# A change to a kernel

A Trainium2 kernel in raw Bass. Each change is traced through the code before it is run; then its result is given, and at the end why.

## The inputs

From the reference program:

~~~python
kernel_name = 'mk_cond_resid_d4_seqx_r4_557a2e'
~~~

The reference program's inputs, by name, type and shape:

~~~text
x: float32 [8, 256, 256]
itok_B_0_2: int32 [8]
fside_Bx8_0: float32 [8, 8]
condB_sharedgateprob: float32 [8]
itok_B_0_8: int32 [8]
itok_B_0_7: int32 [8]
L0_cond_expert_wi: float32 [4, 256, 1024]
L0_cond_expert_wo: float32 [4, 1024, 256]
L0_cond_share_wi: float32 [3, 256, 1024]
L0_cond_share_wo: float32 [3, 1024, 256]
L0_cond_gate_vecs: float32 [3, 4]
L0_cond_gate_w1: float32 [1024, 256]
L0_cond_gate_w2: float32 [256, 4]
L1_cond_Wg: float32 [8, 256, 1024]
L1_cond_Wu: float32 [8, 256, 1024]
L1_cond_Wd: float32 [8, 1024, 256]
L1_cond_Sg: float32 [256, 1024]
L1_cond_Su: float32 [256, 1024]
L1_cond_Sd: float32 [1024, 256]
L2_cond_W1: float32 [10, 256, 64]
L2_cond_b1: float32 [10, 64]
L2_cond_W2: float32 [10, 64, 256]
L2_cond_b2: float32 [10, 256]
L2_cond_gamma: float32 [10, 256]
L2_cond_beta: float32 [10, 256]
L3_cond_weight: float32 [8, 256, 256]
L3_cond_bias: float32 [8, 256]
~~~

## The kernel

This version passes the check below. Parts that the changes do not touch are left out, as marked.

~~~python
import concourse.bass as bass
from concourse import mybir
from contextlib import ExitStack
B, S, D, F = 8, 256, 256, 1024
P = 128
DT = D // P
FT = F // P
NB = 4
BLK = B * S // NB
NSH = 3
NE1 = 9
A2 = 64
CH = 1024
RAW = 4
L0_JOBS = [("shared", 0), ("expert", 0), ("shared", 1), ("expert", 1), ("shared", 2), ("expert", 2), ("expert", 3)]
NJ = len(L0_JOBS)
L0_STEPS = NJ * FT
L0_ALL = NB * L0_STEPS
EX_STEPS = 4 * FT
EX_CH = EX_STEPS // 2
SUMS = [0, 1, 0, 1, 0, 1, 0]
# ... lines 22 to 34 stand in the diff
    q = (k + 1) // 2
    if k == 0 or (k % 2 == 1) != (q % 4 == 0):
        return None
    if first and q == 5 or last_block and q in (9, EX_CH):
        return None
    return q
def local_step(k):
    return FT * job_of_expert(k // FT) + k % FT
# ... lines 43 to 55 left out
def build(nc, xT_d, sh_d, ex_d, l1_d, types_d, types_row_d, gvec_d, gw1_d, gw2_d, prob_d, sgate_d, w1_d, w2_d, b1_d, cols_d, w3_d, bias_d, ident_d, out_d):
# ... lines 57 to 60 left out
    def place(name, shape, dt, over=None, skip=0):
# ... lines 62 to 64 left out
        if over is None:
            at = top[0]
            top[0] += (n + 31) // 32 * 32
        else:
            at = where[over] + skip
# ... lines 70 to 72 left out
    W = place("weights", [P, 6, 2, FT * D], f32r)
# ... lines 74 to 77 left out
    xh = place("x_hi", [P, DT, B * S], f32r)
    xl = place("x_lo", [P, DT, B * S], f32r)
    acc = place("shared_sums", [P, NSH, DT, BLK], f32)
    hid = place("hidden", [P, 2, 2, BLK], f32r)
    gw1 = place("gate_w1", [P, 8, D], f32)
    gw2 = place("gate_w2", [P, 2, 4], f32)
    ones = place("ones", [P, P], f32)
    types = place("types", [P, B], i32)
    typesf = place("types_f", [P, B], f32)
    idx = place("idx", [1, 3, B], i32)
    gvec = place("gate_vecs", [P, 3, 4], f32)
# ... lines 89 to 92 left out
    prob = place("prob", [P, B, NE1 - 1], f32)
    sg = place("shared_gate", [P, B], f32)
    omg = place("one_minus_gate", [P, B], f32)
    coef = place("l1_coef", [P, NE1, B], f32)
# ... lines 97 to 103 left out
    mhalf = place("minus_half", [P, 4], f32)
# ... lines 105 to 109 left out
    diag = place("rstd_diag", [P, 4, P], f32, over="shared_sums", skip=4 * B * D)
# ... lines 111 to 113 left out
    b1 = place("l2_b1", [A2, B], f32, over="shared_sums", skip=4 * B * D + 26 * P)
    var = place("variance", [P, 4], f32, over="shared_sums", skip=4 * B * D + 27 * P)
    rstd = place("rstd", [P, 4], f32, over="shared_sums", skip=4 * B * D + 28 * P)
    w1r = place("l2_w1", [P, B, 2, DT * A2], f32r, over="gate_w1")
    y = place("y", [P, DT, BLK], f32, over="raw")
    sq = place("squares", [P, DT, BLK], f32, over="raw", skip=4096)
    ru = place("l2_hidden", [A2, BLK], f32, over="raw", skip=8192)
    u = place("l2_hidden_r", [A2, 2, BLK], f32r, over="raw", skip=10240)
    w3 = W[:, 3:5].rearrange("p s h n -> p (s h n)").rearrange("p (b h n) -> p b h n", b=B, h=2)
    w2 = W[0:A2, 5].rearrange("p h n -> p (h n)").rearrange("p (b h n) -> p b h n", b=B, h=2)
    ctx = ExitStack()
    with ctx:
        def bank(name, n):
            return ctx.enter_context(nc.psum_tensor(name, [P, n, 512], f32))
        def sem(name):
            return ctx.enter_context(nc.semaphore(name))
        up_ps = bank("up", 4)
# ... lines 131 to 136 stand in the diff
        softp = sem("softp")
        softe = sem("softe")
        w_hi, w_lo = sem("w_hi"), sem("w_lo")
        exin_hi, exin_lo = sem("exin_hi"), sem("exin_lo")
        exout_hi, exout_lo = sem("exout_hi"), sem("exout_lo")
        up_done, down_done = sem("up_done"), sem("down_done")
        hid_hi, hid_lo = sem("hid_hi"), sem("hid_lo")
        sum_taken = sem("sum_taken")
        silu_done, gated_done = sem("silu_done"), sem("gated_done")
        gate_part, gate_up, gate_prod, gate_logits = sem("gate_part"), sem("gate_up"), sem("gate_prod"), sem("gate_logits")
        gate_shift, gate_exp = sem("gate_shift"), sem("gate_exp")
# ... lines 148 to 158 stand in the diff
            return sums[1 if last_e else (job + 1) % 2]
        def gate_ps(tb):
            return sums[0 if isinstance(tb, int) and tb == NB else 1]
        def ex_slot(n):
            return slice(n // 2 % 2 * S, (n // 2 % 2 + 1) * S)
        def last_steps(step, hooks):
            for T in range(40):
                job = T // FT
                step(T, *LAST_JOBS[job])
                for h in hooks.get(T, []):
                    h()
        def placed(stages):
            hooks = {}
            for name in STAGES:
                for u in range(len(WHEN)):
                    if name in stages:
                        hooks.setdefault(WHEN[u][name], []).append((u, STAGES.index(name), stages[name]))
            return {T: [lambda f=f, u=u: f(u) for u, _, f in sorted(v, key=lambda c: c[:2])] for T, v in hooks.items()}
        def unit(u):
            t, n = LAST_JOBS[u]
            return t // S, n // S, t, t % BLK, n
# ... lines 180 to 185 left out
        n_small2 = 3 * B + 1
        @block.sync
        def _(sp):
            def chunk_free(key, more=0):
# ... lines 190 to 193 left out
                if kind == "plain":
                    sp.wait_ge(w_lo, n + 1 + more)
# ... lines 196 to 198 left out
            def load_plain(o, src):
                key = ("plain", o)
                chunk_free(key)
                sp.dma_start(raw[:, raw_slot(key)], src).then_inc(raw_full[raw_slot(key)], 16)
# ... lines 203 to 208 left out
            def load_expert(tb, q, t, fixed=None):
                base = q if fixed is None else q + EX_CH * fixed
# ... lines 211 to 242 left out
            with sp.Fori(0, 4) as i:
                for r in range(12):
# ... lines 245 to 249 left out
                    sp.wait_ge(w_lo, PLAIN0 + 6 + r - 3 + i * 12)
# ... lines 251 to 253 left out
            sp.wait_ge(x_mixed, NB)
            sp.dma_start(ident[:], ident_d).then_inc(small_full, 16)
            for b in range(B):
# ... lines 257 to 261 left out
                sp.dma_start(raw[0:A2, s, 640:896], w2_d[langs[b]]).then_inc(raw_full[s], 16)
                sp.dma_start(cols[:, b], cols_d[langs[b]]).then_inc(small_full, 16)
                sp.dma_start(b1[:, b:b + 1], b1_d[langs[b]]).then_inc(small_full, 16)
                sp.dma_start(biasb[:, b], bias_d[subjs[b]].to_broadcast([P, D])).then_inc(small_full, 16)
# ... lines 266 to 273 left out
        def _(pe):
# ... lines 275 to 278 left out
            def x_block(tb, dt, half, n, t):
                lo = tb * BLK + half * S
                sl = slice(lo, lo + n) if isinstance(tb, int) else bass.ds(lo, n)
                return t[:, dt, sl]
            def l0_up(tb, n, first):
                job, f = L0_JOBS[n // FT], n % FT
# ... lines 285 to 293 stand in the diff
                if job[0] == "shared":
                    N, half = BLK, 0
                    wt = lambda hl, dt: W[:, 2 * job[1], hl, f * D + dt * P:f * D + (dt + 1) * P]
                else:
                    N, half = S, job[1] // 2
                    q = (FT * job[1] + f) // 2
                    if f % 2 == 0:
# ... lines 301 to 306 stand in the diff
                last.then_inc(up_done, 1)
            def l0_down(tb, n, first):
                jj, f = n // FT, n % FT
                job = L0_JOBS[jj]
                step = tb * L0_STEPS + n
                pe.wait_ge(hid_lo, step + 1)
                if f == 0:
                    before = [i for i in range(jj) if SUMS[i] == SUMS[jj]]
                    if before:
                        pe.wait_ge(sum_taken, NJ * tb + before[-1] + 1)
                    elif not first:
                        back = [i for i in range(NJ) if SUMS[i] == SUMS[jj]][-1]
                        pe.wait_ge(sum_taken, NJ * tb - NJ + back + 1)
# ... lines 320 to 322 left out
                if job[0] == "shared":
                    N = BLK
                    if first and f % 4 == 0:
                        pe.wait_ge(w_lo, 1 + 4 * job[1] + 2 * (f // 4) + 2)
                    wt = lambda hl, dt: W[:, 2 * job[1] + 1, hl, f * D + dt * P:f * D + (dt + 1) * P]
                else:
                    N = S
# ... lines 330 to 332 left out
                    wt = lambda hl, dt: exout[:, q % 2, hl, f % 2 * D + dt * P:f % 2 * D + (dt + 1) * P]
# ... lines 334 to 362 left out
            def l1_up(e, par, n, tok, N):
# ... lines 364 to 368 left out
                if n in (0, 4):
                    pe.wait_ge(w_lo, PLAIN0 + 6 * e + 3 * (f // 4) + 2)
                if isinstance(e, int) and e == 0 and f == 0:
                    pe.wait_ge(x_lo, n // FT + 1)
                for m in range(2):
                    ps = up_ps[:, 2 * m + f % 2, :] if N == BLK else up_ps[:, f % 2, m * S:(m + 1) * S]
                    for dt in range(DT):
                        c = slice(f * D + dt * P, f * D + (dt + 1) * P)
                        last = product(ps, W[:, 3 * par + m, 0, c], W[:, 3 * par + m, 1, c],
                                       xh[:, dt, tok:tok + N], xl[:, dt, tok:tok + N], dt == 0, dt == DT - 1)
                last.then_inc(up_done, 1)
            def l1_down(e, par, n, N):
                pe.wait_ge(hid_lo, L0_ALL + e * L1_STEPS + n + 1)
                job, f = n // FT, n % FT
                last_e = isinstance(e, int) and e == NE1 - 1
# ... lines 384 to 390 stand in the diff
                    c = slice(f * D + dt * P, f * D + (dt + 1) * P)
                    last = product(l1_sum(job, last_e)[:, dt, 0:N], W[:, 3 * par + 2, 0, c], W[:, 3 * par + 2, 1, c],
                                   hid[:, f % 2, 0, 0:N], hid[:, f % 2, 1, 0:N], f == 0, f == FT - 1)
                last.then_inc(down_done, 1)
            def l1_expert(e, par, first=False):
                for n in range(L1_STEPS):
                    l1_up(e, par, n, n // FT * BLK, BLK)
# ... lines 398 to 401 left out
                    else:
                        l0_down(NB - 1, L0_STEPS + n - 2, False)
                    if first and n == 3:
                        gate_first(NB)
                    if first and n == 4:
# ... lines 407 to 413 stand in the diff
                if i == 4:
                    pe.wait_ge(out_ready, 3)
                for b in range(b0, b0 + nb):
# ... lines 417 to 422 stand in the diff
            def l2_down_stage(i):
                b0, nb, t0, c0, n = unit(i)
                pe.wait_ge(l2_hid, i + 1)
                for b in range(b0, b0 + nb):
                    c = slice(b % 2 * S, (b % 2 + 1) * S)
                    for dt in range(DT):
                        m = slice(dt * P, (dt + 1) * P)
                        last = product(unit_ps[i][:, dt, c], w2[:, b, 0, m], w2[:, b, 1, m], u[:, 0, c], u[:, 1, c], True, True)
                last.then_inc(l2_down, 1)
            def mean_stage(i):
                b0, nb, t0, c0, n = unit(i)
                pe.wait_ge(y_done, i + 1)
                for dt in range(DT):
                    last = pe.matmul(unit_ps[i][:, 0, c0:c0 + n], ones[:], y[:, dt, c0:c0 + n], start=dt == 0, stop=dt == DT - 1)
                last.then_inc(mean_done, 1)
            def var_stage(i):
                b0, nb, t0, c0, n = unit(i)
                pe.wait_ge(sq_done, i + 1)
                for q in range(c0 // P, (c0 + n) // P):
                    for dt in range(DT):
                        last = pe.matmul(unit_ps[i][:, 1, q:q + 1], sq[:, dt, q * P:(q + 1) * P], ones[:, 0:1],
                                         start=dt == 0, stop=dt == DT - 1)
                last.then_inc(var_done, 1)
            def rstd_stage(i):
                b0, nb, t0, c0, n = unit(i)
                pe.wait_ge(diag_done, i + 1)
# ... lines 449 to 463 stand in the diff
                                  skip_group_check=True)
                        pe.matmul(out[:, dt * P:(dt + 1) * P], xl[:, dt, t], identr[:], start=False, stop=False,
                                  skip_group_check=True)
                        last = pe.matmul(out, xl[:, dt, t], w3[:, b, 0, c], start=False, stop=dt == DT - 1)
                last.then_inc(l3_done, 1)
            l0_block(0, first=True)
            with pe.Fori(1, NB - 1) as tb:
                l0_block(tb)
            l0_block(NB - 1)
            l1_expert(0, 0, first=True)
            l1_expert(1, 1)
            with pe.Fori(1, 4) as i:
# ... lines 476 to 482 stand in the diff
                    l1_down(NE1 - 2, 1, L1_STEPS + T - 2, BLK)
                else:
                    l1_down(NE1 - 1, 0, T - 2, LAST_JOBS[(T - 2) // FT][1])
            last_steps(last_step, hooks)
            for T in range(40, 60):
                if T < 42:
                    l1_down(NE1 - 1, 0, T - 2, S)
                for h in hooks.get(T, []):
                    h()
        @block.scalar
        def _(act):
            A = nc.scalar.activation
            def plain_hi(o, dst, more=0, fills=0):
                key = ("plain", o)
                act.wait_ge(raw_full[raw_slot(key)], raw_fill(key) + fills)
                src = raw[:, raw_slot(key)]
                if len(dst.shape) == 3:
                    src = src.rearrange("p (d n) -> p d n", d=DT)
                A(dst, src, ACT.Copy).then_inc(w_hi, 1)
# ... lines 502 to 507 left out
            def expert_hi(ring, part, s, q, tb, loop):
# ... lines 509 to 512 left out
                A(ring[:, q % 2, 0], raw[:, raw_slot(key), part * 512:(part + 1) * 512], ACT.Copy).then_inc(s, 1)
# ... lines 514 to 519 left out
            def mixed_hi(tb):
# ... lines 521 to 523 left out
                A(xh[:, :, sl], x[:, :, sl], ACT.Copy).then_inc(x_hi, 1)
            def gate_exps(tb):
                act.wait_ge(gate_shift, tb)
                A(gexp[:].rearrange("p b c -> p (b c)"), gexp[:].rearrange("p b c -> p (b c)"), ACT.Exp).then_inc(gate_exp, 1)
            def l0_block(tb, hooks, first=False, last_block=False):
                loop = not isinstance(tb, int)
                for n in range(L0_STEPS):
                    kind, j = L0_JOBS[n // FT]
                    N = BLK if kind == "shared" else S
                    step = L0_STEPS * tb + n
                    act.wait_ge(up_done, step + 1)
# ... lines 535 to 538 left out
                    c = slice(0, BLK) if kind == "shared" else ex_slot(n)
                    A(hid[:, n % 2, 0, c], up_ps[:, n % 4, 0:N], ACT.Relu).then_inc(hid_hi, 1)
                    k = FT * j + n % FT
# ... lines 542 to 546 left out
                        exout_hook(exout_at(k, first, last_block), tb, loop)
                    if not first and n == 4:
                        gate_exps(tb)
                    if not first and n == 4 * FT:
# ... lines 551 to 562 stand in the diff
            hooks[6] = [lambda: expert_hi(exin, 0, exin_hi, 0, 0, False), lambda: expert_hi(exout, 1, exout_hi, 0, 0, False)]
            hooks[7] = [lambda: expert_hi(exin, 0, exin_hi, 1, 0, False)]
            for i in range(5):
                hooks[16 + i] = [lambda i=i: shared_hi(8 + i)]
# ... lines 567 to 571 left out
            with act.Fori(1, NB - 1) as tb:
# ... lines 573 to 575 left out
            hooks = {FT * 4 + 2 + r: [lambda r=r: l1_weights_hi(0, r, 0)] for r in range(6)}
            hooks[FT * 4 + 2].insert(0, lambda: exout_hook(9, NB - 1, False))
            l0_block(NB - 1, hooks, last_block=True)
            def l1_step(e, n, N):
                t, f = e * L1_STEPS + n, n % FT
                act.wait_ge(up_done, L0_ALL + t + 1)
                if not (isinstance(e, int) and t < 2):
                    act.wait_ge(gated_done, t - 1)
                A(sil[:, f % 2, 0:N], up_ps[:, f % 2, 0:N], ACT.Silu).then_inc(silu_done, 1)
                act.wait_ge(gated_done, t + 1)
                act.wait_ge(down_done, L0_ALL + t - 1)
                A(hid[:, f % 2, 0, 0:N], gat[:, f % 2, 0:N], ACT.Copy).then_inc(hid_hi, 1)
            def l1_expert(e, hooks, first=False):
                for n in range(L1_STEPS):
# ... lines 590 to 596 stand in the diff
            def next_weights(e, par, base, i):
                return {4 * (r + 1): [lambda r=r: l1_weights_hi(base + 1, r, 1 - par, 0, 0 if i is None else 48 * (i - 1))]
                        for r in range(6)}
            l1_expert(0, next_weights(0, 0, 0, None), first=True)
# ... lines 601 to 604 left out
            def late_hi(b):
                key = ("plain", PLAIN0 + 6 * NE1 + b)
                s = raw_slot(key)
                before = sum(1 for bb in range(b) if raw_slot(("plain", PLAIN0 + 6 * NE1 + bb)) == s)
                act.wait_ge(raw_full[s], raw_fill(key) + 32 * (before + 1))
# ... lines 610 to 631 stand in the diff
            for T in range(40, 60):
                for h in hooks.get(T, []):
                    h()
        @block.gpsimd
        def _(pool):
            def lo_part(dst, src, hi):
                return nc.gpsimd.tensor_tensor(dst, src, hi.bitcast(f32), ALU.subtract)
# ... lines 639 to 641 left out
                pool.wait_ge(exin_hi, q + EX_CH * tb + 1)
                lo_part(exin[:, q % 2, 1], raw[:, s, 0:512], exin[:, q % 2, 0]).then_inc(exin_lo, 1)
            def mixed_lo(tb):
                pool.wait_ge(x_hi, tb)
# ... lines 646 to 651 stand in the diff
                for q in range(2, EX_CH + 2):
                    if q == 10:
                        mixed_lo(tb)
                    expert_lo(q, tb, True)
            for q in range(2, EX_CH):
                if q == 10:
                    mixed_lo(NB - 1)
                expert_lo(q, NB - 1, False)
            mixed_lo(NB)
            pool.wait_ge(consts, 1)
            for i in range(len(LAST_JOBS)):
                b0, nb, t0, c0, n = unit(i)
                q = slice(c0 // P, (c0 + n) // P)
                pool.wait_ge(var_eps, i + 1)
                nc.gpsimd.tensor_tensor(rstd[:, q], var[:, q], mhalf[:, q], ALU.pow).then_inc(rstd_done, 1)
        @block.vector
        def _(dve):
            V = nc.vector
            n_chain = [0]
            def linked(ins):
                ins.then_inc(chain, 1)
                n_chain[0] = n_chain[0] + 1
                dve.wait_ge(chain, n_chain[0])
            def plain_lo(o, dst, hi, more=0):
                key = ("plain", o)
                dve.wait_ge(w_hi, o + 1 + more)
                src = raw[:, raw_slot(key)]
                if len(dst.shape) == 3:
                    src = src.rearrange("p (d n) -> p d n", d=DT)
                V.tensor_tensor(dst, src, hi.bitcast(f32), ALU.subtract).then_inc(w_lo, 1)
# ... lines 682 to 693 left out
            def constants():
                dve.wait_ge(const_full, 16 * SMALL)
# ... lines 696 to 700 left out
                V.tensor_tensor(coef[:, 0:NE1 - 1, :], prob[:].rearrange("p b e -> p e b"),
                                omg[:].rearrange("p (o b) -> p o b", o=1).to_broadcast([P, NE1 - 1, B]), ALU.mult)
                V.tensor_copy(coef[:, NE1 - 1, :], sg[:]).then_inc(consts, 1)
            def expert_weights():
                dve.wait_ge(softe, 1)
                linked(V.tensor_reduce(gmax[:], gp[:], AX.X, ALU.add))
                linked(V.reciprocal(gmax[:], gmax[:]))
                linked(V.tensor_tensor(gp[:], gp[:], gmax[:].rearrange("p (t o) -> p t o", o=1).to_broadcast([P, 3, 4]),
                                       ALU.mult))
                for t in range(3):
                    dst = wab if t == 0 else wtmp
                    for s in range(2):
                        last = V.tensor_scalar(dst[:, s], typesf[:], float(t), gp[:, t, t + s:t + s + 1],
                                               ALU.is_equal, ALU.mult)
                    linked(last)
# ... lines 716 to 722 stand in the diff
                kind, j = L0_JOBS[jj]
                pair = sums[SUMS[jj]]
                dve.wait_ge(down_done, L0_STEPS * tb + FT * (jj + 1))
                if kind == "shared":
                    V.tensor_copy(acc[:, j], pair[:]).then_inc(sum_taken, 1)
                    return
                b, s = j // 2, j % 2
                if s == 1:
                    dve.wait_ge(sum_taken, NJ * tb + jj)
                p = tb * BLK + b * S
                dyn = not isinstance(tb, int)
                ex = x[:, :, bass.ds(p, S)] if dyn else x[:, :, p:p + S]
                w = wab[:, s, bass.ds(tb * 2 + b, 1)] if dyn else wab[:, s, 2 * tb + b:2 * tb + b + 1]
                if s == 0:
                    V.tensor_scalar(ex, pair[:, :, 0:S], w, None, ALU.mult).then_inc(sum_taken, 1)
                else:
                    V.scalar_tensor_tensor(ex, pair[:, :, 0:S], w, ex, ALU.mult, ALU.add).then_inc(sum_taken, 1)
# ... lines 740 to 776 left out
            def mix(tb, part, b):
                p = (tb - 1) * BLK + b * S
                sl = slice(p, p + S) if isinstance(tb, int) else bass.ds(p, S)
                xb = x[:, :, sl]
                if part == "experts":
                    ins = V.scalar_tensor_tensor(xb, xb, g[:, b, 0:1], xh[:, :, sl].bitcast(f32), ALU.mult, ALU.add)
                elif part == "lo":
                    ins = V.tensor_tensor(xb, xb, xl[:, :, sl].bitcast(f32), ALU.add)
                else:
                    ins = V.scalar_tensor_tensor(xb, acc[:, part, :, b * S:(b + 1) * S], g[:, b, part + 1:part + 2], xb,
                                                 ALU.mult, ALU.add)
                if part != NSH - 1:
                    linked(ins)
                elif b == 1:
                    ins.then_inc(x_mixed, 1)
            MIX_LATER = {16: ("lo", 0), 18: ("lo", 1), 19: (1, 0), 20: (1, 1), 21: (2, 0), 22: (2, 1)}
            def gate_hooks(tb, n):
                if n in (1, 2):
                    if n == 1:
                        dve.wait_ge(sum_taken, NJ * tb)
# ... lines 797 to 799 left out
                if n == 4:
                    gate_shifted(tb)
                if n == 5:
                    gate_probs(tb)
# ... lines 804 to 811 stand in the diff
                loop = not isinstance(tb, int)
                for n in range(L0_STEPS):
                    jj = n // FT
                    kind, j = L0_JOBS[jj]
                    N = BLK if kind == "shared" else S
                    if n == 1 and not first:
                        l0_take(tb - 1, NJ - 1)
                    dve.wait_ge(hid_hi, L0_STEPS * tb + n + 1)
                    c = slice(0, BLK) if kind == "shared" else ex_slot(n)
                    V.scalar_tensor_tensor(hid[:, n % 2, 1, c], up_ps[:, n % 4, 0:N], 0.0,
                                           hid[:, n % 2, 0, c].bitcast(f32), ALU.max, ALU.subtract).then_inc(hid_lo, 1)
                    if n % FT == 1 and jj:
# ... lines 824 to 826 left out
                    if n in PARTIAL_AT:
                        if n == 33:
                            dve.wait_ge(gw1_full, 16)
                        if n == 43:
                            dve.wait_ge(sum_taken, NJ * tb + 5)
# ... lines 832 to 853 left out
            c0 = n_chain[0]
            with dve.Fori(1, NB - 1) as tb:
                n_chain[0] = tb * (CHAIN_OWN + CHAIN_BEFORE) + (c0 - CHAIN_OWN - CHAIN_BEFORE)
                l0_block(tb)
            n_chain[0] = c0 + 2 * (CHAIN_OWN + CHAIN_BEFORE)
            hooks = {FT * 4 + 2 + r: [lambda r=r: l1_lo(0, r, 0)] for r in range(6)}
            hooks[FT * 4 + 2].insert(0, lambda: expert_lo(9, NB - 1, False))
            l0_block(NB - 1, hooks, last_block=True)
# ... lines 862 to 867 stand in the diff
                    w = coef[:, e, b:b + 1] if isinstance(e, int) else coef[:, bass.ds(e, 1), b]
                    last = V.scalar_tensor_tensor(x[:, :, t], l1_sum(job, last_e)[:, :, h * S:(h + 1) * S], w, x[:, :, t],
                                                  ALU.mult, ALU.add)
                last.then_inc(sum_taken, 1)
            def l1_step(e, n, N):
                t, f = e * L1_STEPS + n, n % FT
                uu = up_ps[:, 2 + f % 2, :] if N == BLK else up_ps[:, f % 2, S:2 * S]
                dve.wait_ge(silu_done, t + 1)
                V.tensor_tensor(gat[:, f % 2, 0:N], uu, sil[:, f % 2, 0:N], ALU.mult).then_inc(gated_done, 1)
                dve.wait_ge(hid_hi, L0_ALL + t + 1)
                V.tensor_tensor(hid[:, f % 2, 1, 0:N], gat[:, f % 2, 0:N], hid[:, f % 2, 0, 0:N].bitcast(f32),
# ... lines 879 to 892 left out
            def next_weights(par, base, i):
                return {4 * (r + 1): [lambda r=r: l1_lo(base + 1, r, 1 - par, 0 if i is None else 12 * (i - 1))]
# ... lines 895 to 900 left out
            def late_lo(b):
                o = PLAIN0 + 6 * NE1 + b
                s = raw_slot(("plain", o))
                dve.wait_ge(w_hi, o + 1)
                V.tensor_tensor(w3[:, b, 1], raw[:, s, 0:512], w3[:, b, 0].bitcast(f32), ALU.subtract)
# ... lines 906 to 915 stand in the diff
                dve.wait_ge(l2_up, i + 1)
                if i == 0:
                    dve.wait_ge(small_full, 16 * n_small2)
                    linked(V.tensor_copy(identr[:], ident[:]))
                for b in range(b0, b0 + nb):
                    c = slice(b % 2 * S, (b % 2 + 1) * S)
# ... lines 922 to 928 stand in the diff
                dve.wait_ge(l2_down, i + 1)
                for b in range(b0, b0 + nb):
                    c = slice(b % 2 * S, (b % 2 + 1) * S)
                    for dt in range(DT):
                        last = V.scalar_tensor_tensor(y[:, dt, c], unit_ps[i][:, dt, c], cols[:, b, dt:dt + 1],
                                                      x[:, dt, b * S:(b + 1) * S], ALU.add, ALU.add)
                last.then_inc(y_done, 1)
            def center_stage(i):
                b0, nb, t0, c0, n = unit(i)
# ... lines 938 to 951 stand in the diff
                last.then_inc(diag_done, 1)
            def norm_stage(i):
                b0, nb, t0, c0, n = unit(i)
                c = slice(c0, c0 + n)
# ... lines 956 to 972 stand in the diff
                    h = b % 2
                    last = V.tensor_tensor(ostage[:, i % 2, 2 * h:2 * h + 2],
# ... lines 975 to 983 stand in the diff
                l1_step(NE1 - 1, T, N)
                if T == 1:
                    l1_take(NE1 - 2, 3, 3 * BLK, BLK)
# ... lines 987 to 994 stand in the diff
    import numpy as np
    import concourse.bacc as bacc
    from concourse import mybir
    from concourse.bass_utils import run_bass_kernel_spmd
    v = {k: np.asarray(a) for k, a in inputs.items()}
    def by_rows(w):
        n = w.shape[0]
        return w.reshape(n, DT, P, FT, P).transpose(0, 2, 3, 1, 4).reshape(n, P, FT * D)
    def by_hidden(w):
        n = w.shape[0]
        return w.reshape(n, FT, P, D).transpose(0, 2, 1, 3).reshape(n, P, FT * D)
# ... lines 1006 to 1008 left out
    shared = chunks([by_rows(v["L0_cond_share_wi"]), by_hidden(v["L0_cond_share_wo"])])
# ... lines 1010 to 1044 left out
~~~

## The check

Each version is built for the chip and then run in the instruction-level simulator with its race detector on. The run must end, and the outputs must be finite and agree with the reference within bounds. A version can fail by a data race, a semaphore race, a deadlock, NaN or inf, wrong values, a read of memory that it has not written, or a refusal by the build. The simulator fills memory that was never written with NaN and refuses most reads of bytes that still belong to an earlier tile.

## Change 1, to the kernel above

~~~diff
--- before.py
+++ after.py
@@ -22,13 +22,14 @@
 PLAIN0 = 4 + 4 * NSH
 LAST_JOBS = [(0, BLK), (BLK, BLK), (2 * BLK, BLK), (3 * BLK, S), (3 * BLK + S, S)]
 L1_STEPS = 4 * FT
-STAGES = ["x2", "up", "hid", "down", "res", "mean", "center", "scale", "var", "eps", "rstd", "norm", "x3", "l3", "out"]
-WHEN = [dict(zip(STAGES, [base + n for n in at])) for base, at in (
-    (8, (2, 3, 3, 4, 4, 5, 5, 6, 6, 6, 7, 7, 8, 9, 9)),
-    (16, (2, 3, 3, 4, 4, 5, 5, 6, 6, 6, 7, 7, 8, 9, 9)),
-    (24, (2, 4, 4, 6, 6, 7, 7, 8, 9, 9, 10, 10, 12, 13, 13)),
-    (32, (2, 3, 3, 5, 5, 6, 6, 7, 7, 8, 9, 9, 10, 11, 11)),
-    (40, (2, 3, 3, 4, 4, 5, 5, 6, 6, 6, 7, 7, 8, 9, 9)))]
+STAGES = ["x2a", "x2b", "up", "hid", "down", "res", "mean", "center", "square", "scale", "var", "eps", "diag", "rstd",
+          "norm", "add", "x3a", "x3b", "l3a", "l3b", "out"]
+WHEN = [dict(zip(STAGES, at)) for at in (
+    (10, 10, 11, 11, 12, 12, 13, 13, 13, 14, 14, 14, 15, 15, 15, 16, 16, 16, 17, 17, 17),
+    (18, 18, 19, 19, 20, 20, 21, 21, 21, 22, 22, 22, 23, 23, 23, 24, 24, 25, 26, 26, 26),
+    (26, 26, 27, 28, 28, 29, 30, 30, 31, 31, 31, 32, 33, 33, 34, 35, 36, 36, 37, 38, 38),
+    (34, 34, 35, 36, 37, 37, 38, 38, 38, 39, 39, 39, 40, 41, 42, 44, 49, 49, 50, 53, 56),
+    (42, 42, 43, 44, 45, 46, 47, 48, 48, 49, 49, 50, 51, 52, 53, 54, 55, 55, 56, 56, 57))]
 def job_of_expert(j):
     return [i for i, (kind, n) in enumerate(L0_JOBS) if kind == "expert" and n == j][0]
 def exout_at(k, first, last_block):
@@ -131,6 +132,7 @@
         sums = [bank("sum0", 2), bank("sum1", 2)]
         unit_ps = [sums[0], sums[0], sums[0], up_ps[:, 2:4], sums[0]]
         raw_full = [sem(f"raw_full{i}") for i in range(RAW)]
+        warm = sem("warm")
         const_full, gw1_full = sem("const_full"), sem("gw1_full")
         idx_full = sem("idx_full")
         consts = sem("consts")
@@ -148,11 +150,12 @@
         x_mixed, x_hi, x_lo = sem("x_mixed"), sem("x_hi_done"), sem("x_lo_done")
         chain = sem("dve_chain")
         small_full = sem("small_full")
-        x2_hi, x2_lo = sem("x2_hi"), sem("x2_lo")
-        l2_up, l2_hid, l2_down = sem("l2_up"), sem("l2_hid"), sem("l2_down")
+        x2_done, x2_hi, x2_lo = sem("x2_done"), sem("x2_hi"), sem("x2_lo")
+        l2_up, u_hi, l2_hid, l2_down = sem("l2_up"), sem("u_hi"), sem("l2_hid"), sem("l2_down")
         y_done, mean_done, sq_done, var_done = sem("y_done"), sem("mean_done"), sem("sq_done"), sem("var_done")
+        centered = sem("centered")
         var_eps, rstd_done, diag_done, rstd_bc = sem("var_eps"), sem("rstd_done"), sem("diag_done"), sem("rstd_bc")
-        y_scaled, x3_done = sem("y_scaled"), sem("x3_done")
+        y_scaled, normed, x3_done = sem("y_scaled"), sem("normed"), sem("x3_done")
         x3_hi, x3_lo, l3_done = sem("x3_hi"), sem("x3_lo"), sem("l3_done")
         out_ready, stored = sem("out_ready"), [sem("stored0"), sem("stored1")]
         def l1_sum(job, last_e):
@@ -285,9 +288,7 @@
                 step = tb * L0_STEPS + n
                 if n == 0 and not first:
                     pe.wait_ge(w_lo, 1 + 4 * NSH + tb)
-                if first and job[0] == "shared" and f % 4 == 0:
-                    if n == 0:
-                        pe.wait_ge(w_lo, 1)
+                if first and job[0] == "shared" and f % 4 == 0 and n:
                     pe.wait_ge(w_lo, 1 + 4 * job[1] + 2 * (f // 4) + 1)
                 if not (first and n < 4):
                     pe.wait_ge(hid_lo, step - 3)
@@ -301,6 +302,18 @@
                         pe.wait_ge(exin_lo, q + 1 + tb * EX_CH)
                     wt = lambda hl, dt: exin[:, q % 2, hl, f % 2 * D + dt * P:f % 2 * D + (dt + 1) * P]
                 out = up_ps[:, n % 4, 0:N]
+                if first and n == 0:
+                    for dt in range(DT):
+                        pe.wait_ge(w_hi, 2)
+                        pe.matmul(out, wt(0, dt), x_block(tb, dt, half, N, xh), start=dt == 0, stop=False)
+                    for dt in range(DT):
+                        pe.wait_ge(w_lo, 1)
+                        pe.matmul(out, wt(0, dt), x_block(tb, dt, half, N, xl), start=False, stop=False)
+                    for dt in range(DT):
+                        pe.wait_ge(w_lo, 2)
+                        last = pe.matmul(out, wt(1, dt), x_block(tb, dt, half, N, xh), start=False, stop=dt == DT - 1)
+                    last.then_inc(up_done, 1)
+                    return
                 for dt in range(DT):
                     last = product(out, wt(0, dt), wt(1, dt), x_block(tb, dt, half, N, xh), x_block(tb, dt, half, N, xl),
                                    dt == 0, dt == DT - 1)
@@ -384,7 +397,10 @@
                 if f == 0:
                     if isinstance(e, int) and e == 0 and job == 1:
                         pe.wait_ge(gate_shift, NB)
-                    pe.wait_ge(sum_taken, NB * NJ + 4 * e + job - (0 if last_e and job else 1))
+                    if last_e and job:
+                        pe.wait_ge(x2_done, DT * job)
+                    else:
+                        pe.wait_ge(sum_taken, NB * NJ + 4 * e + job - 1)
                 if n in (0, 4):
                     pe.wait_ge(w_lo, PLAIN0 + 6 * e + 3 * (f // 4) + 3)
                 for dt in range(DT):
@@ -407,7 +423,6 @@
                         gate_second(NB)
             def l2_up_stage(i):
                 b0, nb, t0, c0, n = unit(i)
-                pe.wait_ge(x2_lo, i + 1)
                 pe.wait_ge(w_lo, PLAIN0 + 6 * NE1 + b0 + nb)
                 if i in (1, 2):
                     pe.wait_ge(out_ready, i)
@@ -417,6 +432,8 @@
                     t, c = slice(b * S, (b + 1) * S), slice(b % 2 * S, (b % 2 + 1) * S)
                     for dt in range(DT):
                         m = slice(dt * A2, (dt + 1) * A2)
+                        if b == b0:
+                            pe.wait_ge(x2_lo, DT * i + dt + 1)
                         last = product(unit_ps[i][0:A2, 0, c], w1r[:, b, 0, m], w1r[:, b, 1, m],
                                        xh[:, dt, t], xl[:, dt, t], dt == 0, dt == DT - 1)
                 last.then_inc(l2_up, 1)
@@ -449,15 +466,17 @@
                 pe.matmul(unit_ps[i][:, 1, c0:c0 + n], ones[:],
                           diag[:, c0 // P:(c0 + n) // P].rearrange("p q n -> p (q n)"),
                           start=True, stop=True).then_inc(rstd_bc, 1)
-            def l3_stage(i):
-                b0, nb, t0, c0, n = unit(i)
-                pe.wait_ge(x3_lo, i + 1)
-                for q in range(c0 // P, (c0 + n) // P):
+            def l3_stage(i, part):
+                b0, nb, t0, c0, n = unit(i)
+                half = n // P // 2
+                for q in range(c0 // P + part * half, c0 // P + (part + 1) * half):
                     b = b0 + (q - c0 // P) // 2
                     t = slice(t0 - c0 + q * P, t0 - c0 + (q + 1) * P)
                     out = unit_ps[i][:, q // 2, q % 2 * D:(q % 2 + 1) * D]
                     for dt in range(DT):
                         c = slice(dt * D, (dt + 1) * D)
+                        if q == c0 // P:
+                            pe.wait_ge(x3_lo, DT * i + dt + 1)
                         pe.matmul(out, xh[:, dt, t], w3[:, b, 0, c], start=dt == 0, stop=False)
                         pe.matmul(out, xh[:, dt, t], w3[:, b, 1, c], start=False, stop=False)
                         pe.matmul(out[:, dt * P:(dt + 1) * P], xh[:, dt, t], identr[:], start=False, stop=False,
@@ -476,7 +495,7 @@
                 l1_expert(i * 2, 0)
                 l1_expert(i * 2 + 1, 1)
             hooks = placed({"up": l2_up_stage, "down": l2_down_stage, "mean": mean_stage, "var": var_stage,
-                            "rstd": rstd_stage, "l3": l3_stage})
+                            "rstd": rstd_stage, "l3a": lambda i: l3_stage(i, 0), "l3b": lambda i: l3_stage(i, 1)})
             def last_step(T, tok, N):
                 l1_up(NE1 - 1, 0, T, tok, N)
                 if T < 2:
@@ -551,12 +570,11 @@
                         mixed_hi(tb)
                     for h in hooks.get(n, []):
                         h()
-            for dst, src in ((types, types_d), (gvec, gvec_d), (sg, sgate_d), (prob, prob_d), (gw2, gw2_d)):
-                act.dma_start(dst[:], src).then_inc(const_full, 16)
+            act.wait_ge(warm, 1)
+            A(mhalf[:], mhalf[:], ACT.Copy).then_inc(warm, 1)
             def vec_exp():
                 act.wait_ge(softp, 1)
                 A(gp[:], gp[:], ACT.Exp, scale=10.0).then_inc(softe, 1)
-            act.dma_start(gw1[:], gw1_d).then_inc(gw1_full, 16)
             x_hi0(0)
             shared_hi(1)
             hooks = {n: [lambda o=n + 2: shared_hi(o)] for n in range(6)}
@@ -590,7 +608,7 @@
                     l1_step(e, n, BLK)
                     if first and n == 4:
                         gate_exps(NB)
-                    if first and n == 2 * FT + 6:
+                    if first and n == 2 * FT + 3:
                         mixed_hi(NB)
                     for h in hooks.get(n, []):
                         h()
@@ -610,22 +628,36 @@
                 A(w3[:, b, 0], raw[:, s, 0:512], ACT.Copy)
                 A(w1r[:, b, 0], raw[:, s, 512:640], ACT.Copy)
                 A(w2[:, b, 0], raw[0:A2, s, 640:896], ACT.Copy).then_inc(w_hi, 1)
-            def block_hi(ready, count, done, i):
-                b0, nb, t0, c0, n = unit(i)
-                act.wait_ge(ready, count + i + 1)
-                A(xh[:, :, t0:t0 + n], x[:, :, t0:t0 + n], ACT.Copy).then_inc(done, 1)
-            def scale_stage(i):
-                b0, nb, t0, c0, n = unit(i)
-                act.wait_ge(sq_done, i + 1)
+            def unit_hi(ready, done, i, dt):
+                b0, nb, t0, c0, n = unit(i)
+                act.wait_ge(ready, DT * i + dt + 1)
+                A(xh[:, dt, t0:t0 + n], x[:, dt, t0:t0 + n], ACT.Copy).then_inc(done, 1)
+            def hid_stage(i):
+                b0, nb, t0, c0, n = unit(i)
+                act.wait_ge(l2_up, i + 1)
                 if i == 0:
                     act.wait_ge(small_full, 16 * n_small2)
+                for b in range(b0, b0 + nb):
+                    c = slice(b % 2 * S, (b % 2 + 1) * S)
+                    last = A(u[:, 0, c], unit_ps[i][0:A2, 0, c], ACT.Relu, bias=b1[:, b:b + 1])
+                last.then_inc(u_hi, 1)
+            def square_stage(i):
+                b0, nb, t0, c0, n = unit(i)
+                c = slice(c0, c0 + n)
+                for dt in range(DT):
+                    act.wait_ge(centered, DT * i + dt + 1)
+                    last = A(sq[:, dt, c], y[:, dt, c], ACT.Square)
+                last.then_inc(sq_done, 1)
+            def scale_stage(i):
+                b0, nb, t0, c0, n = unit(i)
                 for b in range(b0, b0 + nb):
                     c = slice(b % 2 * S, (b % 2 + 1) * S)
                     for dt in range(DT):
                         last = A(y[:, dt, c], y[:, dt, c], ACT.Copy, scale=cols[:, b, 2 + dt:3 + dt])
                 last.then_inc(y_scaled, 1)
-            hooks = placed({"x2": lambda i: block_hi(sum_taken, NB * NJ + 32, x2_hi, i), "scale": scale_stage,
-                            "x3": lambda i: block_hi(x3_done, 0, x3_hi, i)})
+            hooks = placed({"x2a": lambda i: unit_hi(x2_done, x2_hi, i, 0), "x2b": lambda i: unit_hi(x2_done, x2_hi, i, 1),
+                            "hid": hid_stage, "square": square_stage, "scale": scale_stage,
+                            "x3a": lambda i: unit_hi(x3_done, x3_hi, i, 0), "x3b": lambda i: unit_hi(x3_done, x3_hi, i, 1)})
             for b in range(B):
                 hooks.setdefault(2 + b, []).insert(0, lambda b=b: late_hi(b))
             last_steps(lambda T, tok, N: l1_step(NE1 - 1, T, N), hooks)
@@ -646,6 +678,10 @@
                 p = (tb - 1) * BLK
                 sl = slice(p, p + BLK) if isinstance(tb, int) else bass.ds(p, BLK)
                 lo_part(xl[:, :, sl], x[:, :, sl], xh[:, :, sl]).then_inc(x_lo, 1)
+            for dst, src in ((types, types_d), (gvec, gvec_d), (sg, sgate_d), (prob, prob_d), (gw2, gw2_d)):
+                pool.dma_start(dst[:], src).then_inc(const_full, 16)
+            pool.wait_ge(w_lo, 2)
+            pool.dma_start(gw1[:], gw1_d).then_inc(gw1_full, 16)
             for q in range(EX_CH + 2):
                 expert_lo(q, 0, False)
             with pool.Fori(1, NB - 1) as tb:
@@ -716,7 +752,7 @@
                     if t:
                         linked(V.tensor_tensor(wab[:], wab[:], wtmp[:], ALU.add))
             V.memset(ones[:], 1.0)
-            V.memset(mhalf[:], -0.5)
+            V.memset(mhalf[:], -0.5).then_inc(warm, 1)
             x_or_shared_lo(0)
             x_or_shared_lo(1)
             def l0_take(tb, jj):
@@ -804,8 +840,9 @@
                 if n in (5, 6):
                     mix(tb, "experts", n - 5)
                     mix(tb, 0, n - 5)
-                if n in MIX_LATER:
-                    mix(tb, *MIX_LATER[n])
+                later = n + 4 if isinstance(tb, int) and tb == NB else n
+                if later in MIX_LATER:
+                    mix(tb, *MIX_LATER[later])
             PARTIAL_AT = {33: 2, 35: 3, 37: 4, 39: 5, 43: 6, 45: 7}
             CHAIN_OWN, CHAIN_BEFORE = 6, 1 + 1 + 1 + 3 + 8
             def l0_block(tb, hooks={}, first=False, last_block=False):
@@ -862,6 +899,15 @@
             def l1_take(e, job, tok, N):
                 last_e = isinstance(e, int) and e == NE1 - 1
                 dve.wait_ge(down_done, L0_ALL + L1_STEPS * e + FT * (job + 1))
+                if last_e:
+                    for dt in range(DT):
+                        for h in range(N // S):
+                            xb = x[:, dt, tok + h * S:tok + (h + 1) * S]
+                            b = tok // S + h
+                            last = V.scalar_tensor_tensor(xb, l1_sum(job, True)[:, dt, h * S:(h + 1) * S],
+                                                          coef[:, e, b:b + 1], xb, ALU.mult, ALU.add)
+                        last.then_inc(x2_done, 1)
+                    return
                 for h in range(N // S):
                     t = slice(tok + h * S, tok + (h + 1) * S)
                     b = tok // S + h
@@ -906,10 +952,10 @@
                 V.tensor_tensor(w1r[:, b, 1], raw[:, s, 512:640], w1r[:, b, 0].bitcast(f32), ALU.subtract)
                 V.tensor_tensor(w2[:, b, 1], raw[0:A2, s, 640:896], w2[:, b, 0].bitcast(f32),
                                 ALU.subtract).then_inc(w_lo, 1)
-            def block_lo(ready, done, i):
-                b0, nb, t0, c0, n = unit(i)
-                dve.wait_ge(ready, i + 1)
-                V.tensor_tensor(xl[:, :, t0:t0 + n], x[:, :, t0:t0 + n], xh[:, :, t0:t0 + n].bitcast(f32),
+            def unit_lo(ready, done, i, dt):
+                b0, nb, t0, c0, n = unit(i)
+                dve.wait_ge(ready, DT * i + dt + 1)
+                V.tensor_tensor(xl[:, dt, t0:t0 + n], x[:, dt, t0:t0 + n], xh[:, dt, t0:t0 + n].bitcast(f32),
                                 ALU.subtract).then_inc(done, 1)
             def hid_stage(i):
                 b0, nb, t0, c0, n = unit(i)
@@ -922,7 +968,7 @@
                     last = V.tensor_scalar(ru[:, c], unit_ps[i][0:A2, 0, c], b1[:, b:b + 1], 0.0, ALU.add, ALU.max)
                 linked(last)
                 c = slice(c0, c0 + n)
-                linked(V.tensor_copy(u[:, 0, c], ru[:, c]))
+                dve.wait_ge(u_hi, i + 1)
                 V.tensor_tensor(u[:, 1, c], ru[:, c], u[:, 0, c].bitcast(f32), ALU.subtract).then_inc(l2_hid, 1)
             def res_stage(i):
                 b0, nb, t0, c0, n = unit(i)
@@ -938,14 +984,15 @@
                 c = slice(c0, c0 + n)
                 dve.wait_ge(mean_done, i + 1)
                 for dt in range(DT):
-                    last = V.scalar_tensor_tensor(y[:, dt, c], unit_ps[i][:, 0, c], -1.0 / D, y[:, dt, c], ALU.mult, ALU.add)
-                linked(last)
-                V.tensor_tensor(sq[:, :, c], y[:, :, c], y[:, :, c], ALU.mult).then_inc(sq_done, 1)
+                    V.scalar_tensor_tensor(y[:, dt, c], unit_ps[i][:, 0, c], -1.0 / D, y[:, dt, c],
+                                           ALU.mult, ALU.add).then_inc(centered, 1)
             def eps_stage(i):
                 b0, nb, t0, c0, n = unit(i)
                 dve.wait_ge(var_done, i + 1)
                 qs = slice(c0 // P, (c0 + n) // P)
                 V.tensor_scalar(var[:, qs], unit_ps[i][:, 1, qs], 1.0 / D, 1e-5, ALU.mult, ALU.add).then_inc(var_eps, 1)
+            def diag_stage(i):
+                b0, nb, t0, c0, n = unit(i)
                 dve.wait_ge(rstd_done, i + 1)
                 for q in range(c0 // P, (c0 + n) // P):
                     last = V.tensor_scalar(diag[:, q], ident[:], rstd[:, q:q + 1], None, ALU.mult)
@@ -956,17 +1003,19 @@
                 dve.wait_ge(y_scaled, i + 1)
                 dve.wait_ge(rstd_bc, i + 1)
                 for dt in range(DT):
-                    last = V.tensor_tensor(y[:, dt, c], unit_ps[i][:, 1, c], y[:, dt, c], ALU.mult)
-                linked(last)
-                for b in range(b0, b0 + nb):
-                    c = slice(b % 2 * S, (b % 2 + 1) * S)
-                    for dt in range(DT):
+                    V.tensor_tensor(y[:, dt, c], unit_ps[i][:, 1, c], y[:, dt, c], ALU.mult).then_inc(normed, 1)
+            def add_stage(i):
+                b0, nb, t0, c0, n = unit(i)
+                for dt in range(DT):
+                    dve.wait_ge(normed, DT * i + dt + 1)
+                    for b in range(b0, b0 + nb):
+                        c = slice(b % 2 * S, (b % 2 + 1) * S)
                         xb = x[:, dt, b * S:(b + 1) * S]
                         last = V.scalar_tensor_tensor(xb, xb, cols[:, b, 4 + dt:5 + dt], y[:, dt, c], ALU.add, ALU.add)
-                last.then_inc(x3_done, 1)
+                    last.then_inc(x3_done, 1)
             def out_stage(i):
                 b0, nb, t0, c0, n = unit(i)
-                dve.wait_ge(l3_done, i + 1)
+                dve.wait_ge(l3_done, 2 * i + 2)
                 if i >= 2:
                     dve.wait_ge(stored[i % 2], 16 * (i // 2))
                 for b in range(b0, b0 + nb):
@@ -975,9 +1024,11 @@
                                            unit_ps[i][:, h].rearrange("p (q n) -> p q n", q=2),
                                            biasb[:, b:b + 1].to_broadcast([P, 2, D]), ALU.add)
                 last.then_inc(out_ready, 1)
-            hooks = placed({"x2": lambda i: block_lo(x2_hi, x2_lo, i), "hid": hid_stage, "res": res_stage,
-                            "center": center_stage, "eps": eps_stage, "norm": norm_stage,
-                            "x3": lambda i: block_lo(x3_hi, x3_lo, i), "out": out_stage})
+            hooks = placed({"x2a": lambda i: unit_lo(x2_hi, x2_lo, i, 0), "x2b": lambda i: unit_lo(x2_hi, x2_lo, i, 1),
+                            "hid": hid_stage, "res": res_stage, "center": center_stage, "eps": eps_stage,
+                            "diag": diag_stage, "norm": norm_stage, "add": add_stage,
+                            "x3a": lambda i: unit_lo(x3_hi, x3_lo, i, 0), "x3b": lambda i: unit_lo(x3_hi, x3_lo, i, 1),
+                            "out": out_stage})
             for b in range(B):
                 hooks.setdefault(2 + b, []).insert(0, lambda b=b: late_lo(b))
             def last_step(T, tok, N):
@@ -987,8 +1038,9 @@
                 elif T % FT == 1:
                     l1_take(NE1 - 1, T // FT - 1, *LAST_JOBS[T // FT - 1])
             last_steps(last_step, hooks)
-            l1_take(NE1 - 1, 4, *LAST_JOBS[4])
             for T in range(40, 60):
+                if T == 42:
+                    l1_take(NE1 - 1, 4, *LAST_JOBS[4])
                 for h in hooks.get(T, []):
                     h()
 def kernel(**inputs):
~~~

### Trace

1. The hunks, in order.
- `STAGES`/`WHEN`: 21 stages per unit, with absolute step numbers.
- New semaphores: `warm`, `x2_done`, `u_hi`, `centered`, `normed`.
- `l0_up`: its first step is split into three passes over `up_ps[:, 0]`, waiting on `w_hi` and `w_lo`.
- `l1_down`: the last expert's jobs 1 to 4 wait on `x2_done`.
- `l2_up_stage`, `l3_stage`: waits per `dt`; l3 is split into two parts.
- ACT start: DMAs leave; a warm copy of `mhalf` arrives. `mixed_hi(NB)` moves from n=22 to n=19.
- ACT units: `unit_hi`, a new `hid_stage` (reads PSUM, writes `u[:, 0]`), a new `square_stage` (`sq`), and scale without `sq_done`.
- Pool: five constant DMAs, and `gw1` after `w_lo` 2.
- DVE: memset increments `warm`; the mix is 4 steps earlier for `NB`; the last take goes by `dt`; hid waits `u_hi`; eps/diag and norm/add are split; out waits `2 * i + 2`; take 4 moves to T=42.

2. Do the tables have the right length and order? Each row has 21 entries. Units 3 and 4 give x2a 34/42, hid 36/44, norm 42/53, add 44/54, x3 49/55, l3a 50/56, l3b 53/56, out 56/57. Unit 3 is always earlier, so counters of the form `i + 1` rise in unit order on each engine.

3. Can the stages deadlock? For unit 0, DVE takes job 0 at T=9, giving `x2_done` 2. ACT x2a and x2b at T=10 wait for 1 and 2; DVE lo at T=10 follows. PE up at 11 waits `x2_lo` 1 and 2. ACT and DVE hid at 11 wait `l2_up` 1; PE down at 12 waits `l2_hid`; res is 12, mean 13, center 13, square 13, var 14, eps 14, diag 15, rstd 15, norm 15. Each wait is on an earlier step or on an earlier stage of the same step. For unit 2, PE down at 28 waits on DVE hid 28; ACT's `l1_step(28)` needs `down_done` through step 26, which PE issues before its hooks. For unit 4, PE issues `l1_down` 38 and 39 at T=40 and 41, and take 4 at T=42 precedes x2 there. No cycle appears.

4. Is `x2_done` right in `l1_down`? Job 1 waits 2, job 4 waits 8, and the takes at T=9 and T=33 reach these. Job 0 waits `sum_taken` 28 + 32 - 1 = 59, the take of expert 7's job 2 out of `sums[1]`. The bank written next is exactly that one.

5. Is the first `l0_up` fed? `x_hi0(0)` and `shared_hi(1)` bring `w_hi` to 2; DVE's two lo instructions bring `w_lo` to 2. Only `dt == 0` of the first pass has `start=True`, and only the last matmul increments `up_done`. Step n=4 still waits 4, so the early return drops no wait.

6. Is `mhalf` safe? ACT waits `warm` 1, which only the memset can supply at that point, and copies -0.5 to itself. Pool reads it after `consts`, from DVE, which earlier waits on `w_hi` from a later ACT instruction. The Trainium skill's PSUM page says the ScalarE and VectorE queues are strict FIFO, which carries that order.

7. Do the Pool DMAs arrive? Five increments of 16 go to `const_full`; the DVE instructions that produce `w_lo` 2 follow only two memsets in the printed code. `SMALL` is not printed, but the same five tensors are moved.

8. The earlier mix: `later = n + 4` puts the mix of the last block at n=12, 14, 15 to 18, after the expert part at 5 and 6. `x_mixed` comes at 18 and `mixed_hi(NB)` at 19. Job 3 starts at n=24 and waits `x_lo`. This order holds.

9. ACT now writes `u`, laid over `raw` at 10240 to 14336, slots 2 and 3. Could a DVE `late_lo` still read there? The last, `late_lo(7)`, is at T=9; `x2_lo` is incremented by DVE at T=10; PE's `l2_up` waits for it, and ACT waits `l2_up`. `pe.wait_ge(x2_lo, DT * i + dt + 1)` closes this one.

10. Reuse of `u`, `sq` and `y`: ACT hid of unit 1 waits `l2_up` 2, issued by PE after down of unit 0 (12 against 19). Square of unit 1 follows `mean_done` 2, which PE issues after var of unit 0. Scale overwrites `y` after square on the same ACT queue, and square waited for both `centered` counts. `small_full` is waited in ACT's `hid_stage` at i=0, before `cols` and `b1` are read. Add waits `normed`, so its read of `y` is ordered.

11. l3: `half` is 2 for n=512 and 1 for n=256; `q == c0 // P` occurs only in part 0 and waits both `dt` counts. Out waits 2, 4, ... 10, matching two increments per unit.

12. PSUM accesses of the two hid stages. ACT: `act.wait_ge(l2_up, i + 1)`, then `A(u[:, 0, c], unit_ps[i][0:A2, 0, c], ACT.Relu, ...)`. DVE: `dve.wait_ge(l2_up, i + 1)`, then `V.tensor_scalar(ru[:, c], unit_ps[i][0:A2, 0, c], ...)`. Is one ordered behind the other? `dve.wait_ge(u_hi, i + 1)` stands after the DVE read and after `linked(last)`; ACT waits for nothing from DVE past `l2_up`. For unit 0 both read bank 0 of `sums[0]`, partitions 0 to 63, columns 0 to 511, in the hooks of T=11. Before the change only DVE read this bank.

13. Does that matter for two reads? The Trainium skill's PSUM page says ScalarE and VectorE reading one bank × quadrant together raise `PSUM_COLLISION` and mostly get wrong data, read against read included. The other shared reads are ordered: L0's DVE read follows `hid_hi`; the S-wide `uu` read follows `silu_done`. Here no line orders the pair. At i=0 DVE's extra `identr` copy only shifts time; units 1 to 4 lack even that.

14. Other PSUM pairs: `l2_down` writes after `l2_hid`, which follows `u_hi` and the DVE read. `rstd` writes bank 1 after diag, behind eps. Unit 3 uses `up_ps` banks 2 and 3 while the narrow steps use 0 and 1. These are ordered.

15. Weighing: the counters, overlays and schedule close. The one open place is the unordered ACT and DVE read of the same PSUM bank in hid, in every unit. Values would be right if the two reads were harmless, so a miss would show as a bank conflict. Whether the detector counts a read against a read is not shown; that is the main doubt. The forecast is a race of the bank-conflict kind, with a pass close behind.

Verdict before the run: it fails with a data race (chance of passing: 47 in 100).

### Result

The version failed with a data race.

~~~text
PsumBankConflict: PSUM bank conflict (core 0): DVE READ(sum0) and the earlier Activation READ(sum0) both use PSUM bank 4, partitions 0-31, and nothing orders them: the earlier instruction is Activation instruction #996 and engine DVE is only synchronized with Activation instructions through #994.
Prior Instruction I-10166 : ACT Activation out=[dt.float32r@l2_hidden_r_96_set+256:[[1024, 64], [1, 256]]] in=[dt.float32@sum0_set+256:[[1024, 64], [1, 256]], dt.float32@l2_b1_89_set+1:[[8, 64], [1, 1]], 1, 0] func=ActivationFunctionType.Relu  update:S[u_hi]++1
Current Instruction I-12720 : DVE TensorScalarPtr wait:S[dve_chain]>=91 out=[dt.float32@l2_hidden_95_set:[[512, 64], [1, 256]]] in=[dt.float32@sum0_set:[[1024, 64], [1, 256]], dt.float32@l2_b1_89_set:[[8, 64], [1, 1]], 0] op0=AluOpType.add reverse0=False op1=AluOpType.max reverse1=False apply_transpose=False is_tensor_scalar_addr=False is_scalar_tensor_tensor=False is_tensor_tensor_scan=False negate_second_output=False 
~~~

## Trying a fix

Step 12 found this fault: Activation #996 is the Relu reading `sum0` at +256, DVE's `TensorScalarPtr` reads it at +0, both in bank 4. DVE waits for `u_hi` only after its read; the repair puts that wait before it, which serves every unit.

~~~diff
--- before.py
+++ after.py
@@ -961,4 +961,5 @@
                 b0, nb, t0, c0, n = unit(i)
                 dve.wait_ge(l2_up, i + 1)
+                dve.wait_ge(u_hi, i + 1)
                 if i == 0:
                     dve.wait_ge(small_full, 16 * n_small2)
@@ -969,5 +970,4 @@
                 linked(last)
                 c = slice(c0, c0 + n)
-                dve.wait_ge(u_hi, i + 1)
                 V.tensor_tensor(u[:, 1, c], ru[:, c], u[:, 0, c].bitcast(f32), ALU.subtract).then_inc(l2_hid, 1)
             def res_stage(i):
~~~

`u_hi` rises on the last Relu of a unit, so both Activation reads precede DVE's. ACT's `hid_stage` needs only `l2_up` and `small_full`, and DVE's `l1_step` of the same T precedes its hooks, so the earlier wait closes no cycle. No count changes. Later stages had not been checked when the run stopped; a second fault in units 1 to 4 or in a left-out line is the main risk. Chance of passing: 85 in 100.

The patched version failed with a data race.

~~~text
RaceCondition: Single-core race (core 0)
WRITE(y_93) without proper synchronization with prior op READ(y_93) which is Activation instruction #1061, but this WRITE is only synchronized with Activation instructions through #1059.
Prior Instruction I-10326 : ACT Activation wait:S[centered]>=5 out=[dt.float32@squares_94_set:[[1024, 128], [1, 512]]] in=[dt.float32@y_93_set:[[1024, 128], [1, 512]], 0, 1, 0] func=ActivationFunctionType.Square 
Current Instruction I-10329 : ACT Activation out=[dt.float32@y_93_set:[[1024, 128], [1, 256]]] in=[dt.float32@y_93_set:[[1024, 128], [1, 256]], 0, dt.float32@l2_cols_88_set+26:[[48, 128], [1, 1]], 0] func=ActivationFunctionType.Copy 
~~~

### A second try, on top of the first

The first fault is gone; a second that it hid now shows, this one on ACT alone. Prior #1061 waits `centered` >= 5, so it is unit 2's `Square` with dt 0, reading 512 columns of `y`; the current instruction is `scale_stage` overwriting the first 256. Change 1 moved the squares to ACT and dropped `act.wait_ge(sq_done, i + 1)` from `scale_stage`, and step 10 relied on the queue. The check wants completion: ACT is synchronized only through #1059. Units 0 and 1 have square at T=13 and 21, scale at 14 and 22, with an `l1_step` and its waits between. Unit 2 has both at T=31; unit 4, at 48 and 49, has no `l1_step` between either. Waiting for the unit's last square before scaling orders all units without moving a stage.

~~~diff
--- before.py
+++ after.py
@@ -650,4 +650,5 @@
                 last.then_inc(sq_done, 1)
             def scale_stage(i):
+                act.wait_ge(sq_done, i + 1)
                 b0, nb, t0, c0, n = unit(i)
                 for b in range(b0, b0 + nb):
~~~

`sq_done` rises once per unit on the second `Square`, so the wait covers both reads of `y`, and its producer stands earlier on the same queue: no deadlock and no changed count. On DVE, `norm` and `add` are linked by `normed`, and the other reuses of `y`, `x` and `diag` pass through another engine's wait. Units 3 and 4 and the tail from T=40 may still be unproven, which is the remaining risk. Chance of passing: 86 in 100.

The patched version passed the check.

The run confirms that both waits together pass the check; the patched version was not run on a chip. The patch cures both faults and keeps the change's stages on ACT. It gives up the overlap of the two `hid_stage` reads, which is the conflict itself. The moved `u_hi` wait also stands before unit 0's `identr` copy, which did not need it. That units 1 to 4 needed the `u_hi` wait, and unit 4 the `sq_done` wait, was not tested alone.

## Why change 1 failed

The deciding rule is in the first message and on the Trainium skill's PSUM page: two engines may not use one bank × quadrant at once, and read against read is included, disjoint columns too. Before the change, DVE alone read this accumulator in the stage. A chip is exposed here: the page measured `PSUM_COLLISION` and wrong read data where such reads overlap. This kernel on a chip was not run.

The second rule is in the second message: for the check, a later ACT instruction that overwrites what an earlier one reads needs a wait or an explicit drain that proves the read finished; its place in the same queue is not enough. Before the change DVE made the squares, and `act.wait_ge(sq_done, i + 1)` ordered scaling behind them. Whether a chip would meet this second fault was not shown.

The trace in hindsight. The forecast was right. Step 12 decided it, by noting that `dve.wait_ge(u_hi, i + 1)` comes after the DVE read; step 13 supplied the page's rule on two reads. The first result settles step 15's doubt: the checker does count a read against a read.

Step 10 fell short: it let scale overwrite `y` behind square on ACT queue order alone, and the run of the first try reported that as a race. Step 15 was therefore wrong to call the PSUM reads the one open place. The patched version puts the dropped wait for `sq_done` back. Step 7 rested partly on `SMALL`, which is not printed.

To carry over. When a change gives a second engine its own access to a PSUM bank × quadrant that another engine already uses, check that a wait orders the two accesses. A shared producer wait does not order them, and two reads on disjoint columns need the order as well. When work moves onto the ACT, DVE or Pool engine that used to wait for it, do not drop that wait on the strength of queue order.
